# A change to a kernel

A Trainium2 kernel in Tile. Each change is traced through the code before it is run; then its result is given, and at the end why.

## The inputs

From the reference program:

~~~python
kernel_name = 'mk_flamingo_gated_d4_seqx_r4_ef3dc3'
~~~

The reference program's inputs, by name, type and shape:

~~~text
x: float32 [8, 256, 256]
ctx_1024: float32 [8, 256, 256]
mask_1x1xSxS2_bk1: bool [1, 1, 256, 256]
mask_BxS2_bf0: bool [8, 256]
g_xattn: float32 [4]
g_ffn: float32 [4]
L0_xattn_Wq: float32 [256, 256]
L0_xattn_Wk: float32 [256, 256]
L0_xattn_Wv: float32 [256, 256]
L0_xattn_Wo: float32 [256, 256]
L0_ffn_Wr: float32 [256, 8]
L0_ffn_br: float32 [8]
L0_ffn_W_up: float32 [4, 256, 682]
L0_ffn_b_up: float32 [4, 682]
L0_ffn_W_down: float32 [8, 682, 256]
L0_ffn_b_down: float32 [8, 256]
L1_xattn_Wq_w: float32 [256, 256]
L1_xattn_Wq_b: float32 [256]
L1_xattn_Wk_w: float32 [256, 256]
L1_xattn_Wk_b: float32 [256]
L1_xattn_Wv_w: float32 [256, 256]
L1_xattn_Wv_b: float32 [256]
L1_xattn_Wo_w: float32 [256, 256]
L1_xattn_Wo_b: float32 [256]
L1_ffn_rhs: float32 [256, 256]
L2_xattn_wq: float32 [256, 256]
L2_xattn_bq: float32 [256]
L2_xattn_wk: float32 [256, 256]
L2_xattn_bk: float32 [256]
L2_xattn_wv: float32 [256, 256]
L2_xattn_bv: float32 [256]
L2_xattn_wo: float32 [256, 256]
L2_xattn_bo: float32 [256]
L2_ffn_w1_w: float32 [1024, 256]
L2_ffn_w1_s: float32 [1024]
L2_ffn_w2_w: float32 [1024, 256]
L2_ffn_w2_s: float32 [1024]
L2_ffn_h1_w: float32 [1024, 1024]
L2_ffn_h1_s: float32 [1024]
L2_ffn_h2_w: float32 [1024, 1024]
L2_ffn_h2_s: float32 [1024]
L2_ffn_w3_w: float32 [256, 1024]
L2_ffn_w3_s: float32 [256]
L3_xattn_Wq: float32 [256, 256]
L3_xattn_bq: float32 [256]
L3_xattn_Wkv: float32 [256, 512]
L3_xattn_bkv: float32 [512]
L3_xattn_Wo: float32 [256, 256]
L3_xattn_bo: float32 [256]
L3_ffn_router_w: float32 [8, 256]
L3_ffn_w1: float32 [8, 256, 1024]
L3_ffn_w2: float32 [8, 1024, 256]
~~~

## The kernel

This version passes the check below. Parts that the changes do not touch are left out, as marked.

~~~python
import heapq
from contextlib import ExitStack
import numpy as np
import concourse.bass as bass
import concourse.tile as tile
from concourse import mybir
from concourse.masks import make_identity
from concourse._compat import with_exitstack
F32 = mybir.dt.float32
F32R = mybir.dt.float32r
BF16 = mybir.dt.bfloat16
I32 = mybir.dt.int32
# ... lines 13 to 17 left out
P = 128
B, S, D = 8, 256, 256
N = B * S
NT = N // P
H, DK = 16, 16
HP = 32
NG = 4
# ... lines 25 to 39 left out
class Plan:
    SWITCH = 1.3
    def __init__(self, hop, pe, **free):
        self.hop = hop
        self.pe = pe
        self.free, self.waiting = {k: list(range(n)) for k, n in free.items()}, {k: [] for k in free}
        self.queue, self.busy = {e: [] for e in "PDA"}, dict.fromkeys("PDA", 0.0)
        self.happened, self.hoping = set(), {}
        self.events, self.now, self.count, self.alive, self.table = [], 0.0, 0, 0, None
# ... lines 49 to 65 left out
    def obey(self, p, c):
        while c is not None:
# ... lines 68 to 77 left out
            if kind == "some":
                n = min(c[2], len(self.free[what]))
                if n == 0:
                    p[2] = None
                    self.waiting[what].append((p[0], self.count, p, lambda number: [number]))
                    return
                value = [self.free[what].pop(0) for _ in range(n)]
            elif kind == "get":
                if not self.free[what]:
                    p[2] = None
                    self.waiting[what].append((p[0], self.count, p, lambda number: number))
# ... lines 89 to 129 left out
    def run(self, gens):
# ... lines 131 to 135 left out
        assert self.alive == 0, (self.alive, {k: len(v) for k, v in self.waiting.items()}, self.hoping.keys())
@with_exitstack
def flamingo_kernel(ctx: ExitStack, tc: tile.TileContext, a: dict, out: bass.AP):
    nc = tc.nc
    const = ctx.enter_context(tc.tile_pool(name="const", bufs=1))
    xp = ctx.enter_context(tc.tile_pool(name="x", bufs=1))
# ... lines 142 to 150 left out
    def psum_m(name, k=None):
        nonlocal n_m
        if k is None:
            k, n_m = n_m % banks, n_m + 1
        return ps_m.tile([P, 512], F32, tag=f"m{k}", name=name)
    def psum_o(name):
        return psum_m(name) if ps_o is None else ps_o.tile([P, 512], F32, tag="o", name=name)
    def open_psum(stack, n, m, o):
# ... lines 159 to 162 left out
        ps_o = stack.enter_context(tc.tile_pool(name=f"ps_o{n}", bufs=o, space=PSUM)) if o else None
    def open_ffn(stack, l):
        nonlocal sm, rt, big
        sm = stack.enter_context(tc.tile_pool(name=f"ffn_small{l}", bufs=2))
        rt = stack.enter_context(tc.tile_pool(name=f"route{l}", bufs=1))
        big = stack.enter_context(tc.tile_pool(name=f"hidden{l}", bufs=2))
    x_t = []
    for i in range(NT):
        x_t.append(xp.tile([P, D], F32, tag=f"x{i}", name=f"x{i}"))
# ... lines 172 to 206 left out
    cols = const.tile([P, P], I32, tag="cols", name="cols")
    nc.gpsimd.iota(cols, pattern=[[1, P]], base=P, channel_multiplier=-1)
# ... lines 209 to 229 left out
    def load_in(l, n, bias, pool, packed, queue=nc.sync):
# ... lines 231 to 253 left out
    def load_v(l, w, pool):
        w["wv"] = pool.tile([P, 2, D], F32, tag=f"wv{l}", name=f"wv{l}")
        nc.sync.dma_start(out=w["wv"], in_=a[f"wv{l}"].rearrange("(c p) n -> p c n", p=P))
        if l > 0:
            w["vb"] = pool.tile([1, D], F32, tag=f"vb{l}", name=f"vb{l}")
# ... lines 259 to 286 left out
    ctxT = []
# ... lines 288 to 308 left out
        for _ in range(3):
# ... lines 310 to 330 left out
        bank = yield "get", "m"
        yield "P", 0.6
        ps = psum_m(f"lnps{n}_{b}", bank).rearrange("p (c t n) -> p c t n", c=2, t=2)
# ... lines 334 to 338 left out
        bank, ps = yield from turn(n, b, xn, rows)
# ... lines 340 to 354 left out
        ps = ps.rearrange("p (t n) -> p t n", t=2)
# ... lines 356 to 362 left out
                nc.tensor.matmul(ps[:, t, :], ones_f[0:1, :], w["vb"], start=False, stop=True)
        return ps
    def step_x(l, b, w, oT, ng):
        bank = yield "get", "m"
        bias = w.get("ob")
# ... lines 368 to 386 left out
    class KeyLayer:
        def __init__(self, l, w, pool, places):
# ... lines 389 to 391 left out
            for k in range(places):
                if l == 0:
                    V = pool.tile([P, 2, H, HP], F32, tag=f"V{l}_{k}", name=f"V{l}_{k}", bufs=1)
# ... lines 395 to 399 left out
        def through(self, b):
            l, w = self.l, self.w
            place = yield "get", f"layer{l}"
            if l > 0:
                kv = act.tile([P, 2 * NG * S], F32, tag=f"kv{l}", name=f"kv{l}_{b}", bufs=1)
# ... lines 405 to 407 left out
            if l == 0:
                kT = act.tile([P, NG, S], F32, tag=f"kT{l}_{place}", name=f"kT{l}_{b}", bufs=1)
                V = self.V[place]
            else:
                kT = kv[:, 0 : NG * S].rearrange("p (g n) -> p g n", g=NG)
                V = kv[:, NG * S :].rearrange("p (t h d) -> p t h d", t=2, h=H)
            nm = self.nm[place]
            def project(i):
# ... lines 416 to 418 left out
                if l == 0:
                    for c in range(2):
                        nc.tensor.matmul(
                            ps[:, 1, :], w["wk"][:, c, i * P : (i + 1) * P], ctxT[b][:, c, :],
# ... lines 423 to 433 left out
                yield "A", 0.5 * len(groups), None
                for k, g in enumerate(groups):
                    nc.scalar.activation(qT[:, g, :], ps[:, k, :], AF.Identity, bias=w["qb"][:, g : g + 1])
                if l == 0:
                    yield "D", 0.45
                    nc.vector.tensor_scalar(kT[:, i, :], ps[:, 1, :], w["kb"][:, i : i + 1], None, ALU.add)
                yield "put", "m", bank
                yield "set", ("qk", l, b, i)
            def all_values():
                bank = yield "get", "m"
                yield "P", 1.85
                ps = values(l, b, w, psum_m(f"v{l}_{b}", bank))
                yield "D", 0.7
                nc.vector.tensor_copy(V[:, :, :, 0:DK], ps.rearrange("p t (h d) -> p t h d", d=DK))
# ... lines 448 to 451 left out
            for g in range(NG):
# ... lines 453 to 460 left out
                left, take = halves()
                while left:
# ... lines 463 to 485 left out
            for g in range(NG):
# ... lines 487 to 490 left out
                left, take = halves()
                while left:
# ... lines 493 to 510 left out
                yield "start", self.weigh(b, g, n_e, e, V, oT)
# ... lines 512 to 514 left out
            for j in range(4):
                nc.sync.dma_start(
                    out=dn[j * 32 : (j + 1) * 32, :],
                    in_=oT[j * HP + DK : j * HP + DK + 1].rearrange("o g n -> o (g n)").rearrange("o (k c) -> o k c", c=32),
                )
            yield "delay", 3.0
# ... lines 521 to 530 left out
            yield "delay", 2.5
            number = yield "get", "tree"
            R = act.tile([P, NG * S], F32, tag=f"tree{number}", name=f"R{l}_{b}", bufs=1)
            for j in range(4):
                nc.sync.dma_start(out=R[j * HP : (j + 1) * HP, :], in_=rd[j].partition_broadcast(HP))
            yield "delay", 3.0
# ... lines 537 to 550 left out
        def exponentials(self, b, g, k, ps, s, e):
            l = self.l
            yield "A", 1.05, "exp"
# ... lines 554 to 556 left out
        def shift(self, b, gp, qT, nm):
# ... lines 558 to 561 left out
            bank = yield "get", "m"
            yield "P", 0.55
            ps = psum_m(f"nmT{l}_{b}_{gp}", bank)
# ... lines 565 to 571 left out
        def weigh(self, b, g, n_e, e, V, oT):
# ... lines 573 to 575 left out
            bank = yield "get", "m"
            yield "P", 1.05
            po = psum_m(f"av{l}_{b}_{g}", bank)[:, 0:S]
            for kt in range(2):
                for j in range(4):
                    nc.tensor.matmul(
                        po[j * HP : (j + 1) * HP, :], V[:, kt, 4 * g + j, :], e[:, j // 2, j % 2, kt, :],
# ... lines 583 to 585 left out
            yield "A", 0.4, None
# ... lines 587 to 589 left out
    class PackedLayer:
        def __init__(self, l, w):
            self.l, self.w = l, w
        def through(self, b):
            l, w = self.l, self.w
            slot = yield "get", "slot"
            if l == 3:
                yield "await", ("kv3", b)
            kv = act.tile([P, 1280], F32, tag=f"kv_{slot}", name=f"kv{l}_{b}", bufs=1)
            nc.sync.dma_start(out=kv, in_=kvd[l][b])
            kT = kv[:, 0:512].rearrange("p (g n) -> p g n", g=2)
            V = kv[:, 512:].rearrange("p (t h k d) -> p t h k d", t=2, h=8, k=3)
            n_x, xb = yield from normed(2 * l, b)
            qT = act.tile([P, 2, 2, S], F32, tag=f"qT_{slot}", name=f"qT{l}_{b}", bufs=1)
            bank = yield "get", "m"
            yield "P", 1.85
            ps = psum_m(f"q{l}_{b}", bank).rearrange("p (g n) -> p g n", g=2)
# ... lines 607 to 612 left out
            yield "A", 2.2, None
            for g in range(2):
                for k in range(2):
                    nc.scalar.activation(
                        qT[:, g, k, :], ps[:, g, :], AF.Identity, bias=w["qb2"][:, g, k : k + 1], scale=half[:, k : k + 1]
# ... lines 618 to 620 left out
            yield from self.attend(b, qT, kT, V, oT)
            yield from step_x(l, b, w, oT, 2)
            yield "put", "slot", slot
    class HeadLayer(PackedLayer):
        def attend(self, b, qT, kT, V, oT):
            l = self.l
            e, n_e = {}, {}
            def scores(qh, kt):
# ... lines 629 to 631 left out
                left, take = halves()
                while left:
# ... lines 634 to 646 left out
            def copied(qh, kt, i, ps, s):
                yield "A", 1.05, None
# ... lines 649 to 652 left out
            def weights(qh, kt):
# ... lines 654 to 661 left out
                for k in range(2):
                    number = yield "get", "tree"
                    yield "D", 1.25
                    m = act.tile([P, 8, P], F32, tag=f"tree{number}", name=f"hm{l}_{b}_{qh}_{kt}_{k}", bufs=1)
                    if k == 0:
# ... lines 667 to 670 left out
                        yield "A", 1.95, "exp"
# ... lines 672 to 680 left out
            def weigh(qh):
                for kt in range(2):
                    yield "await", ("weights", l, b, qh, kt)
                bank = yield "get", "m"
                yield "P", 1.95
                po = psum_m(f"av{l}_{b}_{qh}", bank)[:, 0:S].rearrange("p (g n) -> p g n", g=2)
                for g in range(2):
                    for kt in range(2):
                        for k in range(2):
                            for j in range(4):
                                nc.tensor.matmul(
                                    po[j * HP : (j + 1) * HP, g, :],
                                    V[:, kt, 4 * g + j, k : k + 2, :].rearrange("p k d -> p (k d)"),
# ... lines 694 to 698 left out
                yield "A", 0.4, None
# ... lines 700 to 707 left out
    class QueryLayer(PackedLayer):
        def __init__(self, l, w, pool):
            super().__init__(l, w)
            self.vz = []
            for k in range(3):
                v = pool.tile([P, 4, 3, DK], F32, tag=f"vz{k}", name=f"vz{l}_{k}", bufs=1)
                nc.gpsimd.memset(v[:, :, 1, :], 0.0)
                self.vz.append(v)
        def attend(self, b, qT, kT, V, oT):
            l = self.l
            def weigh(n, g, kt, n_e, e, m, z):
                for i in range(2):
                    yield "await", ("exponentials", n, i)
                n_v = yield "get", "vz"
# ... lines 722 to 724 left out
                nc.vector.tensor_tensor(
                    v[:, :, 0:3:2, :], V[:, kt, 4 * g : 4 * g + 4, 0:3:2, :],
                    z.unsqueeze(3).to_broadcast([P, 4, 2, DK]), ALU.mult,
                )
                bank = yield "get", "m"
                yield "P", 1.05
                po = psum_m(f"av{l}_{b}_{g}_{kt}", bank)[:, 0:S]
# ... lines 732 to 739 left out
                if kt == 0:
                    yield "A", 0.4, None
# ... lines 742 to 748 left out
            def exponentials(n, i, ps, s, m, z, e):
                yield "D", 1.25
                nc.vector.tensor_reduce(m[:, 2 * i : 2 * i + 2], ps, axis=AX.X, op=ALU.max, negate=True)
                yield "A", 2.85, "exp"
                for jj in range(2):
                    for k in range(2):
                        j = 2 * i + jj
                        nc.scalar.activation(
                            e[:, i, jj, k, :], ps[:, jj, k, :], AF.Exp,
                            bias=m[:, j, k : k + 1], accum_out=z[:, j, k : k + 1],
# ... lines 759 to 761 left out
            for g in range(2):
                for kt in range(2):
# ... lines 764 to 768 left out
                    left, take = halves()
                    while left:
# ... lines 771 to 784 left out
    def halves():
        left = [0, 1]
        def take():
            tiles = yield "some", "s", len(left)
            return [(left.pop(0), s) for s in tiles]
        return left, take
    def keys_and_values(l, b, w, kv):
        ng = NG if l == 2 else 2
        k = kv[:, 0 : ng * S].rearrange("p (g n) -> p g n", g=ng)
        if l == 2:
            mu = lp.tile([1, S], U8, tag="mrow_u8", name=f"mrow_u8{b}")
            nc.sync.dma_start(out=mu, in_=a["mask2"][b : b + 1, :])
            mrow = lp.tile([1, S], BF16, tag="mrow", name=f"mrow{b}")
            nc.gpsimd.tensor_scalar(mrow, mu, BIG, None, ALU.mult)
        for g0 in range(0, ng, 2):
            ps = psum_s(f"k{l}_{b}_{g0}")[:, 0]
            for i in range(2):
                g = g0 + i
                for c in range(2):
                    nc.tensor.matmul(
                        ps[:, i, :], w["wk"][:, c, g * P : (g + 1) * P], ctxT[b][:, c, :],
                        start=(c == 0), stop=(c == 1 and l != 2),
                    )
                if l == 2:
                    nc.tensor.matmul(ps[:, i, :], emask, mrow, start=False, stop=True)
                nc.scalar.activation(k[:, g, :], ps[:, i, :], AF.Identity, bias=w["kb"][:, g : g + 1])
            yield 1700
        ps = values(l, b, w, psum_s(f"v{l}_{b}")[:, 0].rearrange("p t n -> p (t n)"))
        if l == 2:
            nc.scalar.copy(
                kv[:, NG * S :].rearrange("p (t h d) -> p t h d", t=2, h=H)[:, :, :, 0:DK],
                ps.rearrange("p t (h d) -> p t h d", d=DK),
            )
        else:
            V = kv[:, 512:].rearrange("p (t h k d) -> p t h k d", t=2, h=8, k=3)
            for t in range(2):
# ... lines 821 to 826 stand in the diff
        kv = big.tile([P, 4, 2, S], F32, tag="h1", name="kvs3").rearrange("p k c n -> p (k c n)")[:, 0:1280]
        kb = w_pool.tile([P, 2], F32, tag="kb3", name="kb3")
        for g in range(NG):
            nc.sync.dma_start(
                out=kb[(g % 2) * 64 : (g % 2 + 1) * 64, g // 2 : g // 2 + 1],
                in_=a["kb3"][:, g : g + 1].rearrange("(j r) o -> j r o", r=HP)[:, :DK, :],
            )
        for c in range(2):
            nc.sync.dma_start(
                out=wt[:, 0, c, :].rearrange("p (h d) -> p h d", d=DK),
                in_=a["wk3"][c * P : (c + 1) * P, :].rearrange("p (h r) -> p h r", r=HP)[:, :, :DK],
# ... lines 838 to 840 left out
        nc.gpsimd.memset(kv[:, 512:].rearrange("p (t h k d) -> p t h k d", t=2, h=8, k=3)[:, :, :, 1, :], 0.0)
        for b in range(B):
            nc.sync.dma_start(
                out=ctx_t[b // 4][:, b % 4], in_=a["ctxT"][:, b * S : (b + 1) * S].rearrange("(c p) n -> p c n", p=P)
            )
        yield "delay", 14.0
        for b in range(B):
            x = ctx_t[b // 4][:, b % 4]
            bank = yield "get", "m"
            yield "P", 1.85
            ps = psum_m(f"k3_{b}", bank).rearrange("p (g n) -> p g n", g=2)
# ... lines 852 to 856 left out
            yield "A", 1.0, None
            for g in range(2):
                nc.scalar.activation(
                    kv[:, g * S : (g + 1) * S], ps[:, g, :], AF.Identity, bias=kb[:, g : g + 1]
                )
            yield "put", "m", bank
            bank = yield "get", "m"
            yield "P", 2.7
            ps = psum_m(f"v3_{b}", bank).rearrange("p (t n) -> p t n", t=2)
# ... lines 866 to 871 left out
            yield "A", 1.0, None
            V = kv[:, 512:].rearrange("p (t h k d) -> p t h k d", t=2, h=8, k=3)
            for t in range(2):
                nc.scalar.copy(V[:, t, :, 0:3:2, :], ps[:, t, :].rearrange("p (h k d) -> p h k d", k=2, d=DK))
            yield "put", "m", bank
            nc.sync.dma_start(out=kvd[3][b], in_=kv)
            yield "set", ("kv3", b)
            yield "delay", 2.0
# ... lines 880 to 884 left out
    def logits(l, b, xb, wr, lg, br=None):
        bank = yield "get", "m"
        yield "P", 0.95
        ps = psum_m(f"lg{l}_{b}", bank)[:, 0 : 2 * E].rearrange("p (t e) -> p t e", e=E)
# ... lines 889 to 912 left out
    def counts_before(name, oh):
# ... lines 914 to 917 left out
        ps = psum_m(f"before{name}")[:, 0 : NT * E]
# ... lines 919 to 921 left out
    def count_all(name, oh):
# ... lines 923 to 925 left out
        ps = psum_m(f"count{name}")[:, 0:E]
        nc.tensor.matmul(ps, ones_b, c, start=True, stop=True)
        return ps
    def split3(name, src, shape):
        parts = []
        for k in range(3):
            h = rt.tile(shape, BF16, tag=f"sp{k}", name=f"{name}{k}")
            nc.vector.tensor_copy(h, src)
            parts.append(h)
# ... lines 935 to 940 left out
    def ffn0(ctx, l, rows, acc, lg, fill):
        nonlocal fw
# ... lines 943 to 947 left out
        nc.sync.dma_start(out=bd, in_=a["bd0"].partition_broadcast(P))
        wus, wds = [], []
        def load_group(g):
# ... lines 951 to 953 left out
            for e in range(2):
                t = fw.tile([P, len(F0C), D], F32, tag="wb", bufs=3, name=f"wd{g}_{e}")
                full = (F0 // P) * P
                src = a["wd0"][2 * g + e]
                nc.sync.dma_start(out=t[:, 0 : F0 // P, :], in_=src[0:full].rearrange("(c p) n -> p c n", p=P))
# ... lines 959 to 964 stand in the diff
        pT = rt.tile([P, N], F32, tag="pT", name="pT")
        for q in range(2):
            ps = psum_s(f"pT{q}").rearrange("p a b n -> p (a b n)")
            for k in range(8):
                i = 8 * q + k
                w = rt.tile([P, J, E], F32, tag="prr", name=f"prr{i}", bufs=3)
                nc.vector.tensor_copy(w, pr[:, i, :].unsqueeze(1).to_broadcast([P, J, E]))
                nc.tensor.transpose(ps[:, k * P : (k + 1) * P], w.rearrange("p j e -> p (j e)"), ident)
# ... lines 973 to 979 stand in the diff
            ge = rt.tile([P, N], BF16, tag="ge", name=f"ge{r}")
            cnt = rt.tile([P, 1], F32, tag="cnt", name=f"cnt{r}", bufs=2)
# ... lines 982 to 984 left out
            ps = psum_m(f"digit{r}")[:, 0:1]
            nc.tensor.matmul(ps, same_e, ok, start=True, stop=True)
            take = rt.tile([P, 1], I32, tag="take", name=f"take{r}", bufs=2)
            if shift > 0:
                nc.vector.tensor_scalar(take, ps, 1.0, float(1 << shift), ALU.subtract, ALU.mult)
# ... lines 990 to 996 stand in the diff
        nc.vector.tensor_copy(thf, ps[:, 0:E])
        sel = rt.tile([P, NT, E], BF16, tag="sel", name="sel")
        eq = rt.tile([P, NT, E], BF16, tag="eq", name="eq")
# ... lines 1000 to 1016 stand in the diff
        nc.vector.scalar_tensor_tensor(place, late, -float(P), rank, ALU.mult, ALU.add)
        nc.vector.scalar_tensor_tensor(place, place, 1.0, sel, ALU.add, ALU.mult)
        nc.vector.tensor_scalar(place, place, 1.0, None, ALU.subtract)
        minus = rt.tile([P, NT, E], F32, tag="minus", name="minus0")
        nc.vector.tensor_scalar(minus, place, -1.0, None, ALU.mult)
# ... lines 1022 to 1037 stand in the diff
                    nc.vector.tensor_scalar(oh, iota_b, place[:, i, e : e + 1], None, ALU.is_equal)
                nc.tensor.matmul(
                    ps[:, e * 4 : (e + 1) * 4], oh, vals[:, i, e].rearrange("p b v -> p (b v)"),
# ... lines 1041 to 1044 left out
        ids = rt.tile([P, 2 * E], I32, tag="ids", name="ids0")
        nc.vector.scalar_tensor_tensor(ids, lists[:, :, 1], float(P), lists[:, :, 0], ALU.mult, ALU.add)
        sg = rt.tile([P, 2 * E], F32, tag="sg", name="sg0")
        fill(2)
        def gather(g):
            gT = big.tile([P, 2, 512], F32, tag="gT", name=f"gT{g}")
            for k in range(4):
# ... lines 1052 to 1059 left out
                ps = psum_m(f"gTp{s}")[:, 0:D].rearrange("p (c n) -> p c n", c=2)
# ... lines 1061 to 1064 left out
        def up(g, gT, wu):
            mid = big.tile([P, len(F0C), 512], F32, tag="mid", name=f"mid{g}")
            for fc, (f0, fn) in enumerate(F0C):
# ... lines 1068 to 1070 left out
                nc.scalar.activation(mid[:fn, fc, :], ps[:fn], AF.Silu, bias=bu[:fn, g, fc : fc + 1])
# ... lines 1072 to 1089 left out
        for g in range(4):
            mid, wd_g = up(g, gT, wu), wd
            if g < 3:
# ... lines 1093 to 1099 stand in the diff
        r = sm.tile([P, 1], F32, tag="qr", name=f"qr{name}", bufs=4)
        nc.vector.reciprocal(r, scale_out)
        t = sm.tile([P, D], F32, tag="qt", name=f"qt{name}", bufs=1)
# ... lines 1103 to 1107 left out
    def ffn1_operand():
        rT = sm.tile([P, 2, D], F32, tag="rT", name="rT", bufs=1)
        nc.sync.dma_start(out=rT, in_=a["rhs1T"].rearrange("(c p) n -> p c n", p=P))
        yield "delay", 70.0
# ... lines 1112 to 1116 left out
        for c in range(2):
            bank = yield "get", "m"
# ... lines 1119 to 1129 left out
        bank = yield "get", "m"
        yield "P", 1.0
        ps = psum_m("sb1", bank)[:, 0:D]
# ... lines 1133 to 1137 left out
    def ffn1(b):
        yield "get", "ffn1"
# ... lines 1140 to 1142 left out
        for t in range(2):
            i = 2 * b + t
            xq.append(sm.tile([P, D], BF16, tag="xq", name=f"xq{i}"))
            sc.append(sm.tile([P, 1], F32, tag="xsc", name=f"xsc{i}"))
# ... lines 1147 to 1149 left out
        for t in range(2):
            bank = yield "get", "m"
# ... lines 1152 to 1156 left out
            yield "A", 0.4, None
            xqT.append(sm.tile([P, 2, P], BF16, tag="xqT", name=f"xqTs{i}"))
            nc.scalar.copy(xqT[t], ps)
            yield "put", "m", bank
        for t in range(2):
            bank = yield "get", "m"
            yield "P", 0.35
            i = 2 * b + t
            po = psum_m(f"f1_{i}", bank)[:, 0:D]
# ... lines 1166 to 1168 left out
            q = sm.tile([P, D], F32, tag="qt", name=f"qo{i}", bufs=1)
            nc.vector.scalar_tensor_tensor(q, po, sc[t], sb1, ALU.mult, ALU.mult)
            nc.vector.tensor_tensor(x_t[i], x_t[i], q, ALU.add)
# ... lines 1172 to 1193 stand in the diff
        nc.vector.tensor_reduce(low, bits, axis=AX.X, op=ALU.max)
        some = pool.tile([P, 1], BF16, tag="some", name="some", bufs=1)
        nc.vector.tensor_scalar(some, low, 0.0, None, ALU.is_gt)
        bank = yield "get", "m"
        yield "P", 0.3
        ps = psum_m("inexact", bank)[:, 0:1]
        nc.tensor.matmul(ps, ones_b, some, start=True, stop=True)
# ... lines 1201 to 1203 left out
    def ffn2(b, scl, s3, exact):
        yield "get", "ffn2_in"
# ... lines 1206 to 1210 left out
        if exact:
            bank, ps = yield from turn(5, b, xn)
            yield "A", 0.6, None
# ... lines 1214 to 1229 left out
        yield "get", "ffn2"
# ... lines 1231 to 1234 left out
        def load_in(q):
            return [
                load(f"{n}_{b}_{q}", [P, 2, 256], a[f"{n}_2T"][:, q * 256 : (q + 1) * 256]) for n in ("w1", "w2")
# ... lines 1238 to 1245 left out
        todo = [lambda q=q: load_in(q) for q in range(4)]
        todo += [lambda wn=wn, q=q: load_mid(wn, q) for wn in ("h1_2T", "h2_2T") for q in range(4)]
        todo.append(load_out)
        ahead = [todo.pop(0)()]
        def next_weights():
            if todo:
                ahead.append(todo.pop(0)())
            return ahead.pop(0)
# ... lines 1254 to 1257 left out
        def split(x, h, q):
            if exact:
                lo, hi = [t[:, 2 * q : 2 * q + 2, :].rearrange("p c n -> p (c n)") for t in h]
                x = x.rearrange("p c n -> p (c n)")
                yield "A", 0.62, None
# ... lines 1263 to 1265 left out
        def finish(k, q, h, ps, banks_f):
            x = h[0][:, 2 * q : 2 * q + 2, :]
            if exact:
                yield "get", "hq"
            yield "A", 0.95, "silu" if k == 0 else "gelu"
# ... lines 1271 to 1294 left out
        for q in range(4):
            wt = next_weights()
            ps, banks_f = [], []
            for k in range(2):
                yield "get", "f"
                banks_f.append((yield "get", "m"))
                yield "P", 4 * len(parts) * us, None, "low"
                ps.append(psum_m(f"w{k}_{b}_{q}", banks_f[k]).rearrange("p (f n) -> p f n", f=2))
# ... lines 1303 to 1316 left out
        for k, wn in ((2, "h1_2T"), (3, "h2_2T")):
            parts = h
            hd = hidden(wn)
            for q in range(4):
                wt = next_weights()
                yield "get", "f"
                bank = yield "get", "m"
                ps = None
                for f in range(2):
                    for c2 in range(4):
                        yield "await", ("hidden", b, 0 if k == 2 else 2, c2)
                        yield "P", 2 * len(parts) * us, None, "low"
                        if ps is None:
                            ps = psum_m(f"{wn}p_{b}_{q}", bank).rearrange("p (f n) -> p f n", f=2)
# ... lines 1331 to 1341 left out
        yield "get", "f"
        bank = yield "get", "m"
        po = None
        for t in range(2):
            for c2 in range(4):
                yield "await", ("hidden", b, 3, c2)
                yield "P", 2 * len(parts) * us, None, "low"
                if po is None:
                    po = psum_m(f"w3p_{b}", bank).rearrange("p (f n) -> p f n", f=2)
# ... lines 1351 to 1366 left out
    def ffn3(ctx, l, rows, acc, lg):
        nonlocal fw
# ... lines 1369 to 1373 left out
        pp = ctx.enter_context(tc.tile_pool(name="pairs3", bufs=1))
# ... lines 1375 to 1407 left out
        ps = psum_m("count3")[:, 0 : 2 * E]
# ... lines 1409 to 1416 left out
        before = psum_m("before3")[:, 0 : 2 * NT * E].rearrange("p (k t e) -> p k t e", k=2, e=E)
        nc.tensor.matmul(before, tri_b, one, start=True, stop=False)
        nc.tensor.matmul(before, ones_b, last[:, :, Z:, :], start=False, stop=True)
        nb_i = rt.tile([P, E], I32, tag="nb_i", name="nb_i")
# ... lines 1421 to 1437 left out
        slot = rt.tile([P, 2, NT], F32, tag="slot", name="slot")
        nc.vector.tensor_reduce(slot, w, axis=AX.X, op=ALU.add)
        nc.vector.tensor_tensor(slot, slot, pos, ALU.add)
        slot_i = rt.tile([P, 2 * NT], I32, tag="slot_i", name="slot_i")
        nc.vector.tensor_copy(slot_i, slot.rearrange("p k t -> p (k t)"))
        hb_i = rt.tile([P, 2 * NT], I32, tag="hb_i", name="hb_i")
        low_i = rt.tile([P, 2 * NT], I32, tag="low_i", name="low_i")
# ... lines 1445 to 1462 left out
        ps = psum_o("lists3")[:, 0 : 2 * HB]
        at = []
        for j in range(2 * NT):
            at.append(pp.tile([P, P], BF16, tag=f"at{j}", name=f"at{j}"))
            if j % 8 in (1, 4, 6):
                nc.scalar.activation(at[j], iota_b, AF.Abs, bias=minus[:, j : j + 1])
                nc.scalar.activation(at[j], at[j], AF.Relu, bias=ones_f[:, 0:1], scale=-1.0)
# ... lines 1470 to 1478 left out
        src = rt.tile([P, HB], I32, tag="src", name="src3")
# ... lines 1480 to 1485 left out
        be = rt.tile([1, B3], F32, tag="be", name="be")
        nc.vector.tensor_reduce(be, ended, axis=AX.X, op=ALU.add)
        be_i = rt.tile([1, B3], I32, tag="be_i", name="be_i")
        nc.vector.tensor_scalar(be_i, be, float(E - 1), None, ALU.min)
        used_i = rt.tile([1, 1], I32, tag="used_i", name="used_i")
# ... lines 1491 to 1495 left out
        dst = rt.tile([P, HB], I32, tag="dst", name="dst3")
# ... lines 1497 to 1531 left out
        def gather(j):
            gT = big.tile([P, 2, 256], F32, tag="gT", name=f"g3T{j}")
            for k in range(2):
# ... lines 1535 to 1540 left out
                ps = psum_m(f"g3Tp{s}")[:, 0:D].rearrange("p (c n) -> p c n", c=2)
# ... lines 1542 to 1602 left out
    nan2 = const.tile([P, B], F32, tag="nan2", name="nan2")
    inexact = const.tile([P, 1], I32, tag="inexact", name="inexact")
    kvd = {
        l: [dram.tile([P, n], F32, tag=f"kv{l}_{b}", name=f"kvd{l}_{b}") for b in range(B)]
# ... lines 1607 to 1609 left out
    with ExitStack() as A:
        open_psum(A, 0, 4, 0)
        lp = A.enter_context(tc.tile_pool(name="lnA", bufs=2))
        kp = A.enter_context(tc.tile_pool(name="keepA", bufs=1))
        wkv = {}
        def finish_rest(ob):
            yield "delay", 55.0
# ... lines 1617 to 1620 left out
        def attention0(mask_rows):
            nonlocal act, sm
            n = "A" if mask_rows == 1 else "B"
            with ExitStack() as A0:
                act = A0.enter_context(tc.tile_pool(name=f"act{n}", bufs=2))
                wp = A0.enter_context(tc.tile_pool(name=f"w_attn{n}", bufs=1))
                sm = A0.enter_context(tc.tile_pool(name=f"sm{n}", bufs=2))
                if mask_rows == 1:
                    load_context(kp, 0, nc.scalar)
                w0 = load_in(0, "wk", "kb", wp, False)
                w0.update(load_in(0, "wq", "qb", wp, False, nc.scalar))
                mu = wp.tile([1, S], U8, tag="mask_row", name="mask0_row_u8")
                nc.sync.dma_start(out=mu, in_=a["mask0"][0:1, :])
                L0 = KeyLayer(0, w0, wp, 3)
                if mask_rows == 1:
                    L0.mrow = wp.tile([1, S], BF16, tag="mrow0", name="mrow0")
                    nc.gpsimd.tensor_scalar(L0.mrow, mu, BIG, None, ALU.mult)
                    load_x((2, 3))
                    load_context(kp, 1)
                load_v(0, w0, wp)
                if mask_rows == 1:
                    load_x((4, 5))
                    load_context(kp, 2)
                load_o(0, w0, wp, False)
                masks = {}
                for name in ("mask0", "mask0T"):
                    masks[name] = wp.tile([P, 2, 256], U8, tag=f"u_{name}", name=f"{name}_u8")
                    nc.sync.dma_start(out=masks[name], in_=a[name].rearrange("(t p) k -> p t k", p=P))
                row_all = wp.tile([P, S], U8, tag="row_all", name="row_all")
                nc.sync.dma_start(out=row_all, in_=a["mask0"][0:1, :].partition_broadcast(P))
                u2 = wp.tile([P, B, S], U8, tag="mask2_u8", name="mask2_u8")
                nc.sync.dma_start(out=u2, in_=a["mask2"].partition_broadcast(P))
                if mask_rows > 1:
                    L0.mb, L0.mbT = [wp.tile([P, 2, 256], BF16, tag=f"b_{name}", name=f"{name}_b") for name in masks]
                    for o, m in zip((L0.mb, L0.mbT), masks.values()):
                        nc.vector.tensor_scalar(o, m, BIG, None, ALU.mult)
                else:
                    wr0.append(load_router(0, kp, "Wr0"))
                    nc.sync.dma_start(out=br0, in_=a["br0"].partition_broadcast(P))
                    for b in range(3, B):
                        load_x((2 * b, 2 * b + 1))
                        load_context(kp, b)
# ... lines 1663 to 1668 stand in the diff
                    yield "D", 0.4
                    m01 = wp.tile([P, 2, 256], BF16, tag="mask_b", name="mask_b")
                    nc.vector.tensor_copy(m01, masks["mask0T"])
                    bank = yield "get", "m"
                    yield "P", 0.5
                    ps = psum_m("masked0", bank)[:, 0:S]
# ... lines 1675 to 1677 left out
                    nan0 = wp.tile([P, S], F32, tag="nan0", name="nan0")
# ... lines 1679 to 1688 left out
                    yield "delay", 10.0
                    yield "D", 2.8
                    nc.vector.tensor_reduce(nan2, u2, axis=AX.X, op=ALU.min)
                    nc.vector.tensor_scalar(nan2, nan2, -1.0, 1.0, ALU.mult, ALU.add)
# ... lines 1693 to 1699 stand in the diff
                    some = wp.tile([P, 1], BF16, tag="differs", name="differs")
                    nc.vector.tensor_reduce(some, m.rearrange("p t k -> p (t k)"), axis=AX.X, op=ALU.max)
                    bank = yield "get", "m"
                    yield "P", 0.3
                    ps = psum_m("rows_differ", bank)[:, 0:1]
# ... lines 1705 to 1708 left out
                def through0(b):
                    yield "get", "batch0"
                    yield from L0.through(b)
                    yield "put", "batch0"
                    yield from rows_and_logits(0, b, rows[0], acc0, wr0[0], lg, br0)
                plan = Plan(0.2, 1.0, m=4, s=2, batch0=3, layer0=3, xn=2, xnT=2, e=3, tree=1)
# ... lines 1715 to 1723 stand in the diff
        with tc.If(nc.values_load(rows_differ[0:1, 0:1], min_val=0, max_val=1) > 0):
# ... lines 1725 to 1745 stand in the diff
        nonlocal lp, act, fw, sm, big
        n = "C" if exact else "G"
        with ExitStack() as C:
# ... lines 1749 to 1751 left out
            wp = C.enter_context(tc.tile_pool(name=f"w_attn{n}", bufs=1))
            L1 = HeadLayer(1, w_head)
            L2, L3 = KeyLayer(2, {}, wp, 1), QueryLayer(3, {}, wp)
            fw = C.enter_context(tc.tile_pool(name=f"w_ffn{n}", bufs=4))
            sm = C.enter_context(tc.tile_pool(name=f"sm{n}", bufs=2))
            big = C.enter_context(tc.tile_pool(name=f"hidden{n}", bufs=2))
            L2.nan = nan2
            wr3 = []
            scl = wp.tile([P, 4, 8], F32, tag="scl", name="scl")
            s3 = wp.tile([P, D], F32, tag="s3", name="s3")
            def load_late():
                L2.w.update(load_qo(2, wp, False))
                nc.sync.dma_start(out=scl, in_=a["s2"])
                nc.sync.dma_start(out=s3, in_=a["s2_3"].partition_broadcast(P))
                L3.w.update(load_qo(3, wp, True))
                wr3.append(load_router(3, wp, "Wr3T"))
                yield "delay", 60.0
# ... lines 1769 to 1771 left out
            def through(b):
                if b > 1:
                    yield "delay", 15.0
# ... lines 1775 to 1782 left out
            plan = Plan(
                0.5, 1.1, m=4, s=2, f=3, slot=2, layer2=1, ffn1=1, ffn2=1, ffn2_in=1, xn=2, xnT=2, e=5, tree=1, vz=3, hq=2,
            )
            with tc.manual_schedule(engines={mybir.EngineType.PE, mybir.EngineType.DVE, mybir.EngineType.Activation}):
                gens = [through(b) for b in range(B)]
                if exact:
                    gens += [keys_and_values_3(wp), load_late()]
                else:
                    gens.append(load_late())
                    plan.happened.update(("kv3", b) for b in range(B))
                plan.run(gens)
# ... lines 1794 to 1797 left out
def _padded_heads(w):
    o = np.zeros((w.shape[0], H, HP), w.dtype)
    o[:, :, :DK] = w.reshape(-1, H, DK)
    return o.reshape(w.shape[0], H * HP)
def _padded_bias(b, one):
    o = np.zeros((H, HP), np.float32)
    if b is not None:
        o[:, :DK] = b.reshape(H, DK)
    o[:, one] = 1.0
    return o.reshape(NG, 4 * HP).T
def _layout(i):
    f = {k: np.asarray(v) for k, v in i.items()}
    d = {
        "x": f["x"].reshape(N, D),
        "ctxT": f["ctx_1024"].reshape(N, D).T,
# ... lines 1813 to 1820 left out
    attn.append(tuple(t for n in "qkvo" for t in (f[f"{p}W{n}_w"].T, f[f"{p}W{n}_b"])))
    p = "L2_xattn_"
    attn.append(tuple(t for n in "qkvo" for t in (f[f"{p}w{n}"].T, f[f"{p}b{n}"])))
    p = "L3_xattn_"
    wkv, bkv = f[p + "Wkv"], f[p + "bkv"]
    attn.append(
        (f[p + "Wq"], f[p + "bq"], wkv[:, :D], bkv[:D], wkv[:, D:], bkv[D:], f[p + "Wo"], f[p + "bo"])
    )
    for l, (wq, bq, wk, bk, wv, bv, wo, bo) in enumerate(attn):
        d[f"wq{l}"], d[f"wk{l}"] = _padded_heads(wq), _padded_heads(wk)
        d[f"wv{l}"], d[f"wo{l}"] = wv, _padded_heads(wo.T).T
        d[f"qb{l}"], d[f"kb{l}"] = _padded_bias(bq, R_KEYMASK), _padded_bias(bk, R_MAX)
        if l > 0:
            d[f"vb{l}"], d[f"ob{l}"] = bv.reshape(1, D), bo.reshape(1, D)
# ... lines 1835 to 1840 left out
    for n in ("w1", "w2", "h1", "h2", "w3"):
        d[f"{n}_2T"] = f[f"L2_ffn_{n}_w"].T
# ... lines 1843 to 1849 left out
def kernel(**inputs):
# ... lines 1851 to 1863 left out
    return r.results[0]["out_dram"].reshape(B, S, D)
~~~

## The check

Each version is built for the chip and then run in the instruction-level simulator with its race detector on. The run must end, and the outputs must be finite and agree with the reference within bounds. A version can fail by a data race, a semaphore race, a deadlock, NaN or inf, wrong values, a read of memory that it has not written, or a refusal by the build. The simulator fills memory that was never written with NaN and refuses most reads of bytes that still belong to an earlier tile. Tile gives a tile its slot at its first write; tiles of one tag take their slots in the order in which the code first writes them, while other ready work may be reordered; a deadlock over slots is found when the kernel is built.

## Change 1, to the kernel above

~~~diff
--- before.py
+++ after.py
@@ -821,6 +821,42 @@
                 nc.scalar.copy(V[:, t, :, 0:3:2, :], ps[:, t, :].rearrange("p (h k d) -> p h k d", k=2, d=DK))
         nc.sync.dma_start(out=kvd[l][b], in_=kv)
         yield 2600
+    def keys_and_values_1(todo, plan, vb, w, kv):
+        yield "delay", 50.0
+        V = kv[:, 512:].rearrange("p (t h k d) -> p t h k d", t=2, h=8, k=3)
+        while todo and plan.alive > 1:
+            b = todo.pop(0)
+            bank = yield "get", "m"
+            yield "P", 1.85, None, "low"
+            ps = psum_m(f"k1_{b}", bank).rearrange("p (g n) -> p g n", g=2)
+            for g in range(2):
+                for c in range(2):
+                    nc.tensor.matmul(
+                        ps[:, g, :], w["wk"][:, c, g * P : (g + 1) * P], ctxT[b][:, c, :], start=(c == 0), stop=(c == 1)
+                    )
+            yield "A", 1.0, None
+            for g in range(2):
+                nc.scalar.activation(
+                    kv[:, g * S : (g + 1) * S], ps[:, g, :], AF.Identity, bias=w["kb"][:, g : g + 1]
+                )
+            yield "put", "m", bank
+            bank = yield "get", "m"
+            yield "P", 1.85, None, "low"
+            ps = psum_m(f"v1_{b}", bank).rearrange("p (t n) -> p t n", t=2)
+            for t in range(2):
+                for c in range(2):
+                    nc.tensor.matmul(
+                        ps[:, t, :], ctxT[b][:, c, t * P : (t + 1) * P], w["wv"][:, c, :], start=(c == 0), stop=(c == 1)
+                    )
+            yield "D", 0.9
+            for t in range(2):
+                nc.vector.tensor_tensor(
+                    V[:, t, :, 0:3:2, :], ps[:, t, :].rearrange("p (h k d) -> p h k d", k=2, d=DK),
+                    vb.rearrange("p (h k d) -> p h k d", k=2, d=DK), ALU.add,
+                )
+            yield "put", "m", bank
+            nc.sync.dma_start(out=kvd[1][b], in_=kv)
+            yield "delay", 8.0
     def keys_and_values_3(w_pool):
         ctx_t = [big.tile([P, 4, 2, S], F32, tag="h0", name=f"ctx3_{k}") for k in range(2)]
         wt = big.tile([P, 4, 2, S], F32, tag="h1", name="wkv3")
@@ -959,6 +995,7 @@
                 nc.sync.dma_start(out=t[0 : F0 - full, F0 // P, :], in_=src[full:F0])
                 wd.append(t)
             return wu, wd
+        fill(2)
         pr = router(0, lg)
         nc.sync.dma_start(out=rows.rearrange("(t p) n -> p t n", p=P)[:, :, D:], in_=pr)
         J = P // E
@@ -973,7 +1010,7 @@
             nc.scalar.copy(pT[:, q * 1024 : (q + 1) * 1024], ps)
         th = rt.tile([P, 1], I32, tag="th", name="th")
         nc.vector.memset(th, 0)
-        fill(4)
+        fill(1)
         for r, shift in enumerate(SHIFTS):
             cand = rt.tile([P, 1], I32, tag="cand", name=f"cand{r}", bufs=2)
             nc.vector.tensor_tensor(cand, th, digits[:, r : r + 1], ALU.bitwise_or)
@@ -990,7 +1027,7 @@
             else:
                 nc.vector.tensor_scalar(take, ps, 4.0, 0.25, ALU.subtract, ALU.mult)
             nc.vector.tensor_tensor(th, th, take, ALU.bitwise_or)
-            fill(2)
+            fill(1)
         ps = psum_m("thT")[:, 0:P]
         nc.tensor.transpose(ps, th.bitcast(F32).to_broadcast([P, P]), ident)
         thf = rt.tile([P, E], F32, tag="thf", name="thf")
@@ -1000,17 +1037,17 @@
         nc.vector.tensor_tensor(sel, pr, bc_t(thf), ALU.is_gt)
         nc.vector.tensor_tensor(eq, pr, bc_t(thf), ALU.is_equal)
         ps = count_all("_gt", sel)
-        fill(3)
+        fill(1)
         need = rt.tile([P, E], F32, tag="need", name="need")
         nc.vector.tensor_scalar(need, ps, -1.0, float(TOPK0), ALU.mult, ALU.add)
         rank = counts_before("_eq", eq)
-        fill(2)
+        fill(1)
         first = rt.tile([P, NT, E], BF16, tag="first", name="first_eq")
         nc.vector.tensor_tensor(first, rank, bc_t(need), ALU.is_lt)
         nc.vector.tensor_tensor(first, first, eq, ALU.mult)
         nc.vector.tensor_tensor(sel, sel, first, ALU.add)
         rank = counts_before("_sel", sel)
-        fill(2)
+        fill(1)
         late = rt.tile([P, NT, E], BF16, tag="late", name="late")
         nc.vector.tensor_scalar(late, rank, float(P), None, ALU.is_ge)
         place = rt.tile([P, NT, E], F32, tag="place", name="place")
@@ -1022,16 +1059,15 @@
         vals = rt.tile([P, NT, E, 2, 2], BF16, tag="vals", name="vals0")
         early = rt.tile([P, NT, E], BF16, tag="early", name="early")
         nc.vector.tensor_scalar(early, late, -1.0, 1.0, ALU.mult, ALU.add)
-        fill(6)
+        fill(2)
         for b, m in enumerate((early, late)):
             nc.vector.tensor_scalar(vals[:, :, :, b, 0], m, part_f, None, ALU.mult)
             nc.vector.tensor_tensor(vals[:, :, :, b, 1], m, iota_t.unsqueeze(2).to_broadcast([P, NT, E]), ALU.mult)
         ps = psum_o("lists0")[:, 0 : E * 4]
         for e in range(E):
-            fill(1)
             for i in range(NT):
                 oh = rt.tile([P, P], BF16, tag="oh", name=f"oh{e}_{i}", bufs=6)
-                if i % 4 == 2:
+                if i % 5 == 2:
                     nc.scalar.activation(oh, iota_b, AF.Abs, bias=minus[:, i, e : e + 1])
                     nc.scalar.activation(oh, oh, AF.Relu, bias=ones_f[:, 0:1], scale=-1.0)
                 else:
@@ -1093,7 +1129,7 @@
                 wu, wd = load_group(g + 1)
                 gT = gather(g + 1)
             down(g, mid, wd_g)
-        fill(100)
+        fill(100, 0)
     def quantise(name, dst, src, scale_out):
         nc.vector.tensor_reduce(scale_out, src, axis=AX.X, op=ALU.max, apply_absolute_value=True)
         nc.vector.tensor_scalar(scale_out, scale_out, 1e-12, 1.0 / 127.0, ALU.max, ALU.mult)
@@ -1172,22 +1208,22 @@
             yield "put", "m", bank
         yield "put", "ffn1"
     def inexact_weights(pool):
-        bits = pool.tile([P, 512], I32, tag="bits", name="bits", bufs=1)
+        bits = pool.tile([P, 256], I32, tag="bits", name="bits", bufs=1)
         nc.gpsimd.memset(bits, 0)
-        yield "delay", 60.0
+        yield "delay", 45.0
         pieces = [
-            a[f"{n}_2T"].rearrange("(p k) n -> p (k n)", p=P)[:, c * 512 : (c + 1) * 512]
+            a[f"{n}_2T"].rearrange("(p k) n -> p (k n)", p=P)[:, c * 256 : (c + 1) * 256]
             for n, rows_n, cols in TERNARY
-            for c in range(rows_n * cols // P // 512)
+            for c in range(rows_n * cols // P // 256)
         ]
         ahead = []
-        for c in range(len(pieces) + 1):
+        for c in range(len(pieces) + 2):
             if c < len(pieces):
-                ahead.append(pool.tile([P, 512], F32, tag="wcheck", name=f"check_{c}", bufs=2))
+                ahead.append(pool.tile([P, 256], F32, tag="wcheck", name=f"check_{c}", bufs=3))
                 nc.sync.dma_start(out=ahead[-1], in_=pieces[c])
-            if c > 0:
-                yield "delay", 4.0
-                yield "D", 0.7
+            if c > 1:
+                yield "delay", 0.8
+                yield "D", 0.4
                 nc.vector.tensor_tensor(bits, bits, ahead.pop(0).bitcast(I32), ALU.bitwise_or)
         nc.vector.tensor_scalar(bits, bits, LOW, None, ALU.bitwise_and)
         low = pool.tile([P, 1], F32, tag="low", name="low", bufs=1)
@@ -1663,6 +1699,7 @@
                     ob = load_biases(wp)
                     w_head.update(load_qo(1, const, True))
                     wkv.update({l: load_kv(l, kp, l != 2) for l in (1, 2)})
+                    nc.sync.dma_start(out=vb1, in_=a["vb1"].partition_broadcast(P))
                 L0.nan = wp.tile([P, 32], F32, tag="nanc", name="nanc")
                 def keyless():
                     yield "delay", 30.0
@@ -1693,7 +1730,7 @@
                     nc.vector.reciprocal(nan2, nan2)
                     nc.vector.tensor_scalar(nan2, nan2, 0.0, None, ALU.mult)
                     yield "D", 1.5
-                    m = wp.tile([P, 2, 256], BF16, tag="differ", name="differ")
+                    m = wp.tile([P, 2, 256], BF16, tag="mask_b", name="differ")
                     nc.vector.tensor_tensor(
                         m, masks["mask0"], row_all.unsqueeze(1).to_broadcast([P, 2, 256]), ALU.not_equal
                     )
@@ -1715,9 +1752,14 @@
                 gens = [*(through0(b) for b in range(B)), keyless()]
                 if mask_rows == 1:
                     gens += [later_constants(), finish_rest(ob), ffn1_operand(), inexact_weights(wp)]
+                    gens.append(keys_and_values_1(todo, plan, vb1, wkv[1], kvs[1]))
                 with tc.manual_schedule(engines={mybir.EngineType.PE, mybir.EngineType.DVE, mybir.EngineType.Activation}):
                     plan.run(gens)
         rows_differ = kp.tile([P, 1], I32, tag="rows_differ", name="rows_differ")
+        kvs = {1: kp.tile([P, 1280], F32, tag="kv1", name="kvs1")}
+        nc.gpsimd.memset(kvs[1][:, 512:].rearrange("p (t h k d) -> p t h k d", t=2, h=8, k=3)[:, :, :, 1, :], 0.0)
+        vb1 = kp.tile([P, D], F32, tag="vb1_all", name="vb1_all")
+        todo = list(range(B))
         wr0 = []
         br0 = kp.tile([P, E], F32, tag="br", name="br0")
         attention0(1)
@@ -1725,21 +1767,23 @@
             load_x(range(NT))
             attention0(S)
         kvp = A.enter_context(tc.tile_pool(name="kvs", bufs=1))
-        kvs = {}
-        for l in (1,):
-            kvs[l] = kvp.tile([P, 1280], F32, tag=f"kv{l}", name=f"kvs{l}")
-            nc.gpsimd.memset(
-                kvs[l][:, 512:].rearrange("p (t h k d) -> p t h k d", t=2, h=8, k=3)[:, :, :, 1, :], 0.0
-            )
+        kvs1 = kvp.tile([P, 1280], F32, tag="kv1b", name="kvs1b")
+        nc.gpsimd.memset(kvs1[:, 512:].rearrange("p (t h k d) -> p t h k d", t=2, h=8, k=3)[:, :, :, 1, :], 0.0)
         kvs[2] = kvp.tile([P, 2 * NG * S], F32, tag="kv2", name="kvs2")
         pad_values(kvs[2][:, NG * S :].rearrange("p (t h d) -> p t h d", t=2, h=H))
+        left = 2 * len(todo) + 3 * B
         def all_keys_and_values():
+            for b in todo:
+                yield from keys_and_values(1, b, wkv[1], kvs1)
             for b in range(B):
-                for l in (1, 2):
-                    yield from keys_and_values(l, b, wkv[l], kvs[l])
+                yield from keys_and_values(2, b, wkv[2], kvs[2])
         work = all_keys_and_values()
-        def fill(n):
-            for _ in range(n):
+        def fill(n, keep=6):
+            nonlocal left
+            for _ in range(min(n, left - keep)):
+                next(work)
+                left -= 1
+            if left == 0:
                 next(work, None)
         ffn0(1, rows[0], acc0, lg, fill)
     def late(exact):
~~~

### Trace

1. The hunks in order.
 - A new generator `keys_and_values_1` uses PSUM tags `m0..m3` through the plan, the SBUF tile `kv`, and DRAM `kvd[1][b]`.
 - `ffn0` gains `fill(2)` before `router`. Six other fills shrink, the per-expert `fill(1)` goes, and `i % 4 == 2` becomes `i % 5 == 2`. The last call is `fill(100, 0)`.
 - `inexact_weights` halves its pieces to 256 columns, with three `wcheck` slots instead of two.
 - `attention0` gains a DMA into `vb1`. `differ` takes the tag `mask_b`, and one generator is appended.
 - Pool `kp` gains `kv1` (5120 bytes per partition) and `vb1_all` (1024 bytes).
 - `kvp` holds `kv1b` in place of `kv1`. `fill` counts with `left`.

2. Names and first writes. `kvs`, `vb1` and `todo` are bound before `attention0(1)`. The new DMA `nc.sync.dma_start(out=vb1, ...)` stands beside `wkv.update(...)`, both emitted before `gens.append(keys_and_values_1(...))`. `_layout` makes `vb1` as `bv.reshape(1, D)`, so the broadcast supplies 256 values to each partition of a `[P, 256]` tile. The singleton row has the form of `a["mask0"][0:1, :].partition_broadcast(P)` going into `[P, S]`. `w["kb"]` comes from `load_kv`, whose body is left out. `finish_rest` starts at 55.0, after the generator's 50.0, and its four lines are also left out. Nothing printed shows it writing `kb`.

3. Arithmetic of the new generator. K uses two groups g, each with matmuls c=0 (start) and c=1 (stop), into `ps[:, g, :]` of 256 fp32. Both groups share one 2 KiB bank. Does the second start damage the first? The Trainium skill's PSUM page says `first_mm` clears bits over the bank, not data. Group g=0 is complete before g=1 begins, so its data stays. The V matmuls run in the same sequence, t=0 complete before t=1.

4. The old path added the bias inside `values` with a matmul on `w["vb"]`. The new one omits that matmul and adds `vb` on VectorE. Shapes: `V[:, t, :, 0:3:2, :]` is [128, 8, 2, 16]; `ps[:, t, :]` with k=2, d=16 is [128, 8, 2, 16]; `vb` gives the same. One input lies in PSUM and one in SBUF, which respects the skill's limit of one PSUM tensor input for VectorE. The output is fp32 in SBUF. The bias is added exactly once.

5. Does the DMA of `kv` read unwritten bytes? Columns 0..511 come from the two activations. In columns 512..1279 the slots k=0 and k=2 come from the two adds, and k=1 from `nc.gpsimd.memset(kvs[1][:, 512:]...)`, emitted before `attention0(1)`. That is 2·8·3·16 = 768 columns, so all 1280 are written. The next batch's activations overwrite `kv` while the last DMA may be reading. This is one tile, and Tile tracks the write-after-read, so the 8.0 delay only avoids a stall. No race there.

6. Bank ownership. Each `yield "get", "m"` precedes `psum_m(..., bank)`, and `put` follows the emission of the reader. Only one bank is held at a time, and nothing else is requested with it except engine turns. Could the plan fail to end? The loop test is `todo and plan.alive > 1`. When every other generator has finished, `alive` is 1 and the loop leaves at its next test, so it neither awaits an event nor keeps the others waiting. The four-field `"P", 1.85, None, "low"` matches the form in `ffn2`. `alive == 0` at the end is reachable.

7. Can a batch be lost or done twice? `b = todo.pop(0)` removes it before work, and once popped the body runs to its DMA. If the plan completes batches 0..m-1, `todo` holds m..7 and `all_keys_and_values` does `for b in todo` into `kvs1`. Every `kvd[1][b]` has one writer. The conditional `attention0(S)` skips the generator, and K and V depend on the context only, so the results stay valid.

8. Counting `fill`. For l=1, `ng` is 2: one `yield 1700` and one `yield 2600`, so 2. For l=2, `ng` is 4: two plus one, so 3. Hence `left = 2 * len(todo) + 3 * B` is exact: 24 with none left over, 40 with all. `next(work)` without a default can raise StopIteration only past the count. With 24, the first `fill(2)` gives 22. At left=7, `fill(2)` takes min(2, 1)=1. At 6 it takes zero, and a negative range is empty. `fill(100, 0)` takes the rest, and at zero `next(work, None)` runs off the end. `nonlocal left` binds to the function-level name, while the `left, take = halves()` uses are local to their own generators.

9. Does the early `fill(2)` meet an open `psum_s` tile? It precedes `router` and the `pT` loop, and that loop contains no fill. Each step emits its PSUM reader before yielding. `ctxT`, `wkv` and `lp` exist by then. If `todo` is empty, `kvs1` is only memset and never read.

10. `inexact_weights`. c=0 and c=1 load two pieces. c=2 loads the third and consumes piece 0. c=3 loads piece 3 into slot 0, already read in code order. At c=len and len+1 the last two are consumed, so len pops match len loads. Three live tiles fit `bufs=3`. 256-wide pieces divide whatever 512-wide ones divided, and the OR covers the same words.

11. The shared tag `mask_b`, one slot. `m01` is written, then a bank is fetched and a matmul follows; `differ` is written and reduced. If the two sit in separate generators, could `differ` be written between the copy and the matmul of `m01`? The slot would then wait for a matmul emitted later. Some lines between `m01` and `differ` are left out. If `differ` starts near 14 and `m01` at 30, the pieces do not interleave: `differ` and its reduction are emitted together. One generator holding both would be sequential too. Not fully closed, but no printed line makes the interleaving happen.

12. One-hot split: i = 2, 7, 12 go to ScalarE, the others to VectorE. Both forms give the same 0/1 tile from `place` or its negative `minus`. Removing `fill(1)` takes away no producer.

13. Space. In attention A: +6144 bytes in `kp`, minus 1024 for `bits`, minus 1024 for `wcheck` (4096 to 3072), minus 1024 for `differ`, net +3072. During `ffn0`: +6144. The total cannot be formed, since most tiles are left out.

14. Weighing. The riskiest new access is the repeated write and DMA read of `kv`, closed by `nc.sync.dma_start(out=kvd[1][b], in_=kv)` on a tracked tile. Coverage is closed by `todo.pop(0)` with `for b in todo`. Left open, in order, are SBUF room and the `mask_b` interleaving, neither shown to fail. The forecast is a pass.

Verdict before the run: it passes the check (chance of passing: 77 in 100).

### Result

The version passed the check. It also gave the right result on a Trainium2 chip.

## Why change 1 passed

A near version deadlocked:

~~~text
DeadlockException: Deadlock detected!
Tile vb1_168 (needed by I-289, InstDMACopy from kernel.py::1702) is waiting for a slot of tag 'vb1' (without tag= or offset=, a tile's tag is its name) of pool 'keepA' (bufs=1); all of that tag's slots are held by vb1_279.
Tile mrow_u84_6678 (needed by I-6679, InstDMACopy from kernel.py::796) is waiting for a slot of tag 'mrow_u8' of pool 'lnA' (bufs=2); all of that tag's slots are held by mrow_u82_6129, mrow_u83_6218.
Tile mrow2_6131 (needed by I-6132, InstTensorScalarPtr from kernel.py::798) is waiting for a slot of tag 'mrow' of pool 'lnA' (bufs=2); all of that tag's slots are held by mrow0_5997, mrow1_6064.
[cut]
~~~

From that version to this one:

~~~diff
--- before.py
+++ after.py
@@ -1759,5 +1759,5 @@
         kvs = {1: kp.tile([P, 1280], F32, tag="kv1", name="kvs1")}
         nc.gpsimd.memset(kvs[1][:, 512:].rearrange("p (t h k d) -> p t h k d", t=2, h=8, k=3)[:, :, :, 1, :], 0.0)
-        vb1 = kp.tile([P, D], F32, tag="vb1", name="vb1")
+        vb1 = kp.tile([P, D], F32, tag="vb1_all", name="vb1_all")
         todo = list(range(B))
         wr0 = []
~~~

The easiest place to break was the tag of the new bias tile. `load_v` already makes `w["vb"] = pool.tile([1, D], F32, tag=f"vb{l}", ...)`, which for layer 1 is tag `vb1`. `wkv.update({l: load_kv(l, kp, l != 2) for l in (1, 2)})` passes it pool `kp`, named `keepA`, likely through `load_v`; the body of `load_kv` is left out. Tiles of one tag in one pool share that tag's slots, and `kp` has `bufs=1`.

The broadcast bias is a second tile in `kp`, used by the new generator while `w["vb"]` is still needed by `values` for batches left in `todo`. `tag="vb1_all"` gives it a slot of its own.

The near version differs only in `tag="vb1", name="vb1"`, and the tag decides the slot. Its message names that slot: `vb1_168`, needed by the DMA I-289, waits while `vb1_279` holds tag `vb1` of `keepA`. I-289 comes from line 1702, which by the hunk's numbering is `nc.sync.dma_start(out=vb1, ...)`, written after `wkv.update`. The holder is likely the one-row tile, whose slot stays taken until its last reader, the later `values` matmul. The `mrow` and `mrow_u8` waits are likely downstream. The sharing rule comes from Tile and the message; the exact cycle is cut.

The reused `kv` is a single tile with tracked accesses, and `left` matches the generator's yields.

The trace in hindsight. The forecast was right, but the danger the near version exposed was not examined. Step 2 checked that `vb1` is bound and written, and step 1 listed `vb1_all`, yet neither compared it with the tag `vb{l}` in `load_v`. Step 14's "The riskiest new access is the repeated write and DMA read of `kv`" is false: the riskiest was `vb1`, kept safe by its tag. Recounted and true: 24 or 40 fill steps, 768 columns, +3072 and +6144 bytes, len pops for len loads. Steps 2, 11 and 13 leaned on left-out lines. The pass settles step 11's `mask_b` doubt and step 13's room for this build.

To carry over. When a change adds a tile to a `bufs=1` pool, compare its tag, including tags built from f-strings in helpers given that pool, with those of tiles still to be read.
